# A change to a kernel

A Trainium2 kernel in Tile. Each change is traced through the code before it is run; then its result is given, and at the end why.

## The kernel

This version passes the check below. Parts that the changes do not touch are left out, as marked.

~~~python
from contextlib import ExitStack
import concourse.bass as bass
import concourse.tile as tile
from concourse import mybir
from concourse.masks import make_identity
from concourse._compat import with_exitstack
F32 = mybir.dt.float32
BF16 = mybir.dt.bfloat16
I32 = mybir.dt.int32
I16 = mybir.dt.int16
AF = mybir.ActivationFunctionType
ALU = mybir.AluOpType
AX = mybir.AxisListType
PSUM = bass.MemoryType.PSUM
DRAM = bass.MemoryType.DRAM
P = 128
C = 256
H = W = 32
N = H * W
HALF = N // 2
NT = N // P
EPS = 1e-5
NH, KD, HD = 16, 16, 64
DH, HID = NH * HD, 1024
PW = W + 1
PF = 1152
NCH = PF // P
TR = PW * PW
CORNERS = [(0, 0), (0, 1), (1, 0), (1, 1)]
CB = 64
K2 = 9
G3, GC = 4, 32
GK = G3 * K2
# ... lines 34 to 37 left out
QP = N // 4
# ... lines 39 to 44 left out
COL, NCOL = {}, 0
for _name, _n in _COLS:
    COL[_name] = NCOL
    NCOL += _n
BN_L1A, BN_L1B, BN_L1C, BN_L3A, BN_L3B = 0, 1, 2, 4, 5
def interior(flat, rows=H, row0=0):
    o = (row0 + 1) * PW
    return flat[:, o : o + rows * PW].rearrange("c (r w) -> c r w", w=PW)[:, :, 1 : W + 1]
def tap(flat, t, rows, row0):
    o = (row0 + t // 3) * PW + t % 3
    return flat[:, o : o + rows * PW].rearrange("c (r w) -> c r w", w=PW)[:, :, 0:W]
def window(flat, sx, sy, rows=H, row0=0):
    o = (row0 + sy) * VW + sx
    return flat[:, o : o + rows * VW].rearrange("c (r w) -> c r w", w=VW)[:, :, 0:W]
def pixels(ap):
    return ap.rearrange("c (r w) -> c r w", w=W)
@with_exitstack
def conv_seq_kernel(ctx: ExitStack, tc: tile.TileContext, d: dict, out: bass.AP):
    nc = tc.nc
    x_in = d["x"]
    B = x_in.shape[0]
    const = ctx.enter_context(tc.tile_pool(name="const", bufs=1))
    dram = ctx.enter_context(tc.tile_pool(name="dram", bufs=1, space=DRAM))
    x = const.tile([P, 2, B, N], F32, name="x")
    for b in range(B):
        nc.sync.dma_start(x[:, :, b, :], x_in[b].rearrange("(t p) h w -> p t (h w)", p=P))
    ident = const.tile([P, P], F32, name="ident")
    make_identity(nc, ident)
    eps = const.tile([P, 1], F32, name="eps")
    nc.vector.memset(eps, EPS)
    vec = const.tile([P, NCOL], F32, name="vec")
    nc.scalar.dma_start(vec, d["vec"])
    def col(name, i=0, n=1, p=P):
        o = COL[name] + i
        return vec[:p, o : o + n]
    bn_s = const.tile([P, 7], F32, name="bn_s")
    bn_t = const.tile([P, 7], F32, name="bn_t")
    nc.scalar.activation(bn_s, col("bn_v", 0, 7), AF.Sqrt, bias=eps)
    nc.vector.reciprocal(bn_s, bn_s)
    nc.vector.tensor_mul(bn_s, bn_s, col("bn_g", 0, 7))
    nc.vector.tensor_mul(bn_t, bn_s, col("bn_m", 0, 7))
    nc.vector.tensor_sub(bn_t, col("bn_b", 0, 7), bn_t)
    shift_dcn = const.tile([P, 1], F32, name="shift_dcn")
    nc.vector.tensor_mul(shift_dcn, bn_s[:, BN_L1B : BN_L1B + 1], col("dcn_b"))
    nc.vector.tensor_add(shift_dcn, shift_dcn, bn_t[:, BN_L1B : BN_L1B + 1])
    shift_out = const.tile([P, 2], F32, name="shift_out")
    nc.vector.tensor_mul(shift_out, bn_s[:, BN_L3B : BN_L3B + 2], col("b_out", 0, 2))
    nc.vector.tensor_add(shift_out, shift_out, bn_t[:, BN_L3B : BN_L3B + 2])
    stats = const.tile([P, 3, 2, B * 2, 6], F32, name="stats")
    mv = const.tile([P, 3, 2, 2], F32, name="mv")
    def batch_norm(i, gamma, beta, pre=None):
        for t in range(2):
            nc.vector.bn_aggr(mv[:, i, t, :], stats[:, i, t, :, :].rearrange("p n s -> p (n s)"))
        mean, var = mv[:, i, :, 0], mv[:, i, :, 1]
        s = const.tile([P, 2], F32, name=f"norm_s{i}")
        t_ = const.tile([P, 2], F32, name=f"norm_t{i}")
        if pre is not None:
            nc.vector.tensor_mul(var, var, pre)
            nc.vector.tensor_mul(var, var, pre)
            nc.vector.tensor_mul(mean, mean, pre)
        nc.scalar.activation(s, var, AF.Sqrt, bias=eps)
        nc.vector.reciprocal(s, s)
        nc.vector.tensor_mul(s, s, gamma)
        nc.vector.tensor_mul(t_, mean, s)
        nc.vector.tensor_sub(t_, beta, t_)
# ... lines 110 to 115 stand in the diff
        wk = w.tile([P, 2, 256], F32, name="wk")
        for dst, name in ((wq, "wqT"), (wk, "wkT")):
# ... lines 118 to 124 stand in the diff
        bv = w.tile([P, 8], F32, name="bv")
        nc.scalar.dma_start(bv, d["bv"].rearrange("(t p) -> p t", p=P))
        bq4 = w.tile([P, 2], F32, name="bq4")
        bk = w.tile([P, 2], F32, name="bk")
        for dst, name in ((bq4, "bq"), (bk, "bk")):
            for c in range(4):
                src = d["vec"][:, COL[name] + c : COL[name] + c + 1].rearrange("(n r) o -> n r o", r=32)
                for j in range(4):
                    r0 = (c % 2) * 64 + j * KD
                    nc.scalar.dma_start(dst[r0 : r0 + KD, c // 2 : c // 2 + 1], src[j, 0:KD, :])
        nc.vector.tensor_scalar_mul(bq4, bq4, 4.0)
        row16 = w.tile([P, 1], F32, name="row16")
        nc.vector.tensor_add(row16, ident[:, 16:17], ident[:, 48:49])
        nc.vector.tensor_add(row16, row16, ident[:, 80:81])
        nc.vector.tensor_add(row16, row16, ident[:, 112:113])
        qs = [w.tile([P, N], F32, name=f"q{i}") for i in range(2)]
        ks = [w.tile([P, N], F32, name=f"k{i}") for i in range(2)]
        for i in range(2):
            nc.gpsimd.memset(qs[i], 0.0)
            nc.vector.tensor_copy(ks[i], row16.to_broadcast([P, N]))
        ones = w.tile([P, HD], F32, name="ones_a")
        nc.vector.memset(ones, 1.0)
        yp = s0.enter_context(tc.tile_pool(name="a_y", bufs=1))
        qp = s0.enter_context(tc.tile_pool(name="a_q", bufs=1))
        vp = s0.enter_context(tc.tile_pool(name="a_v", bufs=2))
        op = s0.enter_context(tc.tile_pool(name="a_o", bufs=4))
        ep = s0.enter_context(tc.tile_pool(name="a_e", bufs=6))
        ap = s0.enter_context(tc.tile_pool(name="a_t", bufs=4))
        sp = s0.enter_context(tc.tile_pool(name="a_s", bufs=2))
        ps_s = s0.enter_context(tc.tile_pool(name="ps_s", bufs=3, space=PSUM))
        ps_p = s0.enter_context(tc.tile_pool(name="ps_p", bufs=3, space=PSUM))
        ps_v = s0.enter_context(tc.tile_pool(name="ps_v", bufs=2, space=PSUM))
        for b in range(B):
# ... lines 158 to 160 left out
        s1, t1 = batch_norm(0, col("g1", 0, 2), col("b1", 0, 2))
        def bank():
            return ps_p.tile([P, 512], F32, name="pb")
        bpv = w.tile([P, 2], F32, name="bpv")
        for t in range(2):
            ps = bank()
            for i in range(8):
                nc.tensor.matmul(ps[:, 0:1], wp[:, i, t * P : (t + 1) * P], bv[:, i : i + 1], start=i == 0, stop=i == 7)
            nc.vector.tensor_add(bpv[:, t : t + 1], ps[:, 0:1], col("bp", t))
        ys, qus, vss, outs = {}, {}, {}, {}
        def normed(b, t):
            if t == 0:
                ys[b] = yp.tile([P, 2, N], F32, name="y")
            nc.vector.tensor_scalar(ys[b][:, t, :], x[:, t, b, :], s1[:, t : t + 1], t1[:, t : t + 1], ALU.mult, ALU.add)
        def project_qk(b, g2, i):
            if i == 0:
                qus[b, g2] = [qp.tile([P, N], F32, name=n) for n in ("qu", "ku")]
            which, h = ((0, 0), (1, 0), (1, 1), (0, 1))[i]
            wt, scale, bias = ((wq, 4.0, bq4), (wk, 1.0, bk))[which]
            cols = slice(h * HALF, (h + 1) * HALF)
            ps = bank()
            for t in range(2):
                nc.tensor.matmul(ps, wt[:, t, g2 * P : (g2 + 1) * P], ys[b][:, t, cols], start=t == 0, stop=t == 1)
            nc.scalar.activation(qus[b, g2][which][:, cols], ps, AF.Identity, bias=bias[:, g2 : g2 + 1], scale=scale)
        def spread(b, g):
            for u, dst in zip(qus[b, g // 2], (qs[g % 2], ks[g % 2])):
                for j in range(4):
                    r0 = (g % 2) * 64 + j * KD
                    nc.sync.dma_start(dst[32 * j : 32 * j + KD, :], u[r0 : r0 + KD, :])
        def project_v(b, g, i):
            if i == 0:
                vss[b, g] = vp.tile([P, NT, 256], F32, name="v")
            ps = bank()
            for mt in (2 * i, 2 * i + 1):
                for t in range(2):
                    nc.tensor.matmul(
                        ps[:, (mt % 2) * 256 : (mt % 2 + 1) * 256], ys[b][:, t, mt * P : (mt + 1) * P],
                        wv[:, t, g * 256 : (g + 1) * 256], start=t == 0, stop=t == 1,
                    )
            nc.scalar.copy(vss[b, g][:, 2 * i : 2 * i + 2, :], ps.rearrange("p (m c) -> p m c", c=256))
        maxima = {}
        def score_max(m, j, s):
            b, g, h = m
            q, k = qs[g % 2], ks[g % 2]
            if m not in maxima:
                maxima[m] = sp.tile([P, 4, 4, 2], F32, name="pm")
            qt, kh = s // 2, s % 2
            ps = bank()
            r = slice(32 * j, 32 * j + KD)
# ... lines 210 to 212 left out
        def enter_max(m):
            b, g, h = m
            nm = sp.tile([P, 32], F32, name="nm")
            nc.vector.memset(nm[:, 16:32], 0.0)
            nc.vector.tensor_reduce(
                nm[:, 0:16].rearrange("p (j q) -> p j q", q=4), maxima.pop(m).rearrange("p q j k -> p j q k"), AX.X, ALU.max, negate=True
            )
            line = sp.tile([32, P], F32, name="line")
# ... lines 221 to 225 left out
        es = {}
        def exps(m, kt, j):
            b, g, h = m
            q, k = qs[g % 2], ks[g % 2]
            if j % 2 == 0:
                es[m, kt, j // 2] = ep.tile([P, 2, HALF], F32, name="e")
            ps = ps_s.tile([P, HALF], F32, name="sc")
            r = slice(32 * j, 32 * j + 32)
            nc.tensor.matmul(ps, k[r, kt * P : (kt + 1) * P], q[r, h * HALF : (h + 1) * HALF], start=True, stop=True)
            nc.scalar.activation(es[m, kt, j // 2][:, j % 2, :], ps, AF.Exp)
        avs, sums = {}, {}
        def attend(m, kt, pair):
            b, g, h = m
            if kt == 0:
                avs[m, pair] = ps_v.tile([P, HALF], F32, name="av")
            av, e = avs[m, pair], es[m, kt, pair]
            for i in range(2):
                j = 2 * pair + i
                nc.tensor.matmul(
# ... lines 245 to 255 stand in the diff
                nc.scalar.copy(outs[b, g, pair][:, h * HALF : (h + 1) * HALF], avs.pop((m, pair)))
        rows = {}
        def total(m, pair):
            ps = bank()
            for i in range(2):
# ... lines 261 to 266 stand in the diff
        def scale(m, pair):
            b, g, h = m
            o = outs[b, g, pair][:, h * HALF : (h + 1) * HALF]
            nc.gpsimd.tensor_mul(o, rows.pop((m, pair)), o)
        def add_projected(b, g, t, h):
            ps = bank()
            for i in range(2):
# ... lines 274 to 278 left out
            if g == 0:
                nc.vector.scalar_tensor_tensor(xs, ps, bpv[:, t : t + 1], xs, ALU.add, ALU.add)
# ... lines 281 to 284 left out
        groups = [(b, g) for b in range(B) for g in range(4)]
        blocks = [(b, g, h) for b, g in groups for h in range(2)]
        nblk = len(blocks)
# ... lines 288 to 290 left out
        def plan(step, half, f, *args):
            work.setdefault((step, half), []).append(lambda: f(*args))
        for n, m in enumerate(blocks):
            b, g, h = m
            t0 = n * NT
            i = groups.index((b, g)) + 1
            nxt = groups[i] if i < len(groups) else None
            if nxt and h == 0:
                if nxt[1] % 2 == 0:
                    for i in range(4):
                        plan(t0 + i // 2, i % 2, project_qk, nxt[0], nxt[1] // 2, i)
                plan(t0 + (2 if nxt[1] % 2 == 0 else 0), 0, spread, *nxt)
# ... lines 303 to 319 stand in the diff
            for pair in range(2):
                for e in range(2):
                    if 0 <= t + 1 < steps:
                        exps(blocks[ne[0]], ne[1], 2 * pair + e)
                    if nm[0] < nblk:
                        score_max(blocks[nm[0]], 2 * (1 - pair) + e, nm[1])
                if 0 <= t < steps:
                    attend(blocks[t // NT], t % NT, pair)
                for f in work.pop((t, pair), ()):
                    f()
        with tc.manual_schedule(engines={mybir.EngineType.PE, mybir.EngineType.Activation, mybir.EngineType.DVE, mybir.EngineType.Pool}):
            for t in range(2):
                normed(0, t)
            for i in range(4):
                project_qk(0, 0, i)
            spread(0, 0)
            for i in range(4):
                project_v(0, 0, i)
            for t in range(-AHEAD, steps + 2 * NT):
                step(t)
            assert not work
    acc_d = dram.tile([B, P, 2, N], I16, name="acc_d")
# ... lines 342 to 371 stand in the diff
        ws = w.tile([P, 2, 9, C], BF16, name="ws")
        xbs = [w.tile([P, 2, PF], BF16, name=f"xb{i}") for i in range(2)]
# ... lines 374 to 402 stand in the diff
            nc.scalar.activation(ws[:, t], wf, AF.Sign)
            nc.scalar.activation(wf, wf, AF.Abs)
            size = w.tile([P, C], F32, name=f"size{t}")
            nc.vector.tensor_reduce(size, wf.rearrange("p k o -> p o k"), AX.X, ALU.add)
            return size
        def scale_signs(sizes):
            ps = bank()
            for o in range(2):
                for t in range(2):
                    nc.tensor.matmul(ps[:, o : o + 1], sizes[t][:, o * P : (o + 1) * P], ones, start=t == 0, stop=t == 1)
            nc.vector.tensor_scalar_mul(scaling, ps[:, 0:2], 1.0 / (9 * C))
        hids = {}
# ... lines 415 to 423 stand in the diff
            ps = po.tile([P, HALF], F32, name="po")
            for ht in range(8):
                nc.tensor.matmul(ps, w2[:, ht, t * P : (t + 1) * P], hids[b, h, ht], start=ht == 0, stop=ht == 7)
            xs = x[:, t, b, h * HALF : (h + 1) * HALF]
            nc.vector.scalar_tensor_tensor(xs, ps, col("bb2", t), xs, ALU.add, ALU.add)
        def corners(pool, wpool, pos, mask, npts, order):
            shape = [P, NT, npts, 2]
            nc.vector.tensor_scalar(pos, pos, -1.0, float(H), ALU.max, ALU.min)
            near = pool.tile(shape, I32, name="near")
            nc.vector.tensor_copy(near, pos)
# ... lines 434 to 436 left out
            nc.vector.tensor_tensor(over, low, pos, ALU.is_gt)
            nc.vector.tensor_sub(low, low, over)
            nc.vector.tensor_scalar_min(low, low, float(H - 1))
            hi = over
            nc.vector.tensor_sub(hi, pos, low)
            lo = pos
            nc.vector.tensor_scalar(lo, hi, -1.0, 1.0, ALU.mult, ALU.add)
            iy, ix = order
            cell = pool.tile([P, NT, npts], F32, name="cell")
            nc.vector.scalar_tensor_tensor(cell, low[:, :, :, iy], float(PW), low[:, :, :, ix], ALU.mult, ALU.add)
            wts = wpool.tile([P, NT, npts, 4], F32, name="wts")
            wm = pool.tile([P, NT, npts], F32, name="wm")
            for dy, wy in ((0, lo), (1, hi)):
                nc.vector.tensor_mul(wm, wy[:, :, :, iy], mask)
# ... lines 451 to 453 left out
        def write_table(dst, v, shift):
            nc.sync.dma_start(dst[0 : P - shift], v[shift:P, 0, :])
            body = dst[P - shift : (NCH - 1) * P - shift]
            nc.sync.dma_start(body.rearrange("(t p) c -> p t c", p=P), v[:, 1 : NCH - 1, :])
            tail = (NCH - 1) * P - shift
            nc.sync.dma_start(dst[tail:TR], v[0 : TR - tail, NCH - 1, :])
        tables, offs, wtss, idxs, gs, sts, xcs = {}, {}, {}, {}, {}, {}, {}
        def reduced(b):
            ps = bank()
# ... lines 463 to 505 stand in the diff
        def gather(b, t):
            g = gp.tile([P, K2, 4 * CB], F32, name="g")
            for k in range(K2):
                nc.gpsimd.indirect_dma_start(
                    out=g[:, k, :], out_offset=None, in_=tables[b],
                    in_offset=bass.IndirectOffsetOnAxis(ap=idxs[b][:, t, k : k + 1], axis=0),
# ... lines 512 to 550 stand in the diff
            h2 = h2s[b]
            pss = [bank() for _ in range(2)]
            for h in range(2):
                r = slice(h * CB, (h + 1) * CB)
                nc.tensor.matmul(pss[h], c3[r, t * P : (t + 1) * P], h2[r, :], start=True, stop=True)
            i = BN_L1C + t
            for h in range(2):
                xs = x[:, t, b, h * HALF : (h + 1) * HALF]
                nc.vector.scalar_tensor_tensor(xs, pss[h], bn_s[:, i : i + 1], xs, ALU.mult, ALU.add)
            xs = x[:, t, b, :]
            nc.scalar.activation(xs, xs, AF.Relu, bias=bn_t[:, i : i + 1])
        def sign(b):
# ... lines 563 to 569 stand in the diff
                    nc.tensor.matmul(
                        ps, ws[:, t, k, o * P : (o + 1) * P], tap(xbs[b % 2][:, t, :], k, H // 2, h * H // 2),
                        start=n == 0, stop=n == 17,
# ... lines 573 to 611 stand in the diff
    with ExitStack() as s3_:
        w = s3_.enter_context(tc.tile_pool(name="d_w", bufs=1))
        wc = w.tile([P, 2, 9, P], F32, name="wc")
        nc.sync.dma_start(wc, d["l3_wcv1"].rearrange("(t p) k o -> p t k o", p=P))
        winp = w.tile([P, P], F32, name="winp")
        nc.sync.dma_start(winp, d["l3_winp"])
        wout = w.tile([P, C], F32, name="wout")
        nc.sync.dma_start(wout, d["l3_wout"])
        binp = w.tile([P, 1], F32, name="binp")
        nc.sync.dma_start(binp, d["l3_binp"].unsqueeze(1))
# ... lines 622 to 627 left out
        for src, dst in ((wom0, wom), (bom0, bom)):
            for i in range(2):
                nc.vector.tensor_copy(
                    dst[:, i * GK : (i + 1) * GK].rearrange("p (k g) -> p g k", g=G3),
                    src[:, i : 2 * GK : 2].rearrange("p (g k) -> p g k", k=K2),
                )
            nc.vector.tensor_copy(
                dst[:, 2 * GK :].rearrange("p (k g) -> p g k", g=G3), src[:, 2 * GK :].rearrange("p (g k) -> p g k", k=K2),
            )
        center = w.tile([P, P], F32, name="center")
        nc.vector.tensor_scalar_add(center, ident, -1.0 / P)
# ... lines 639 to 643 left out
        nc.vector.tensor_copy(identb, ident)
        xpad = w.tile([P, 2, PF], F32, name="xpad")
        nc.gpsimd.memset(xpad, 0.0)
        h3s = [w.tile([P, PF], F32, name=f"h3_{i}") for i in range(2)]
# ... lines 648 to 650 left out
        largest = w.tile([P, B], F32, name="largest")
        sb = s3_.enter_context(tc.tile_pool(name="d_sb", bufs=2))
        one = s3_.enter_context(tc.tile_pool(name="d_one", bufs=1))
        gp = s3_.enter_context(tc.tile_pool(name="d_g", bufs=4))
        pp = s3_.enter_context(tc.tile_pool(name="d_ps", bufs=2, space=PSUM))
        pw = s3_.enter_context(tc.tile_pool(name="d_pw", bufs=2, space=PSUM))
        pa = s3_.enter_context(tc.tile_pool(name="d_pa", bufs=1, space=PSUM))
        def bank3():
            return pp.tile([P, 512], F32, name="ps")
        group = w.tile([P, G3], F32, name="group")
        nc.vector.tensor_reduce(group, ident.rearrange("p (g c) -> p g c", c=GC), AX.X, ALU.add)
        sel = w.tile([SR, SB, P], BF16, name="sel")
        for s in range(SB):
            spread = sb.tile([P, SB, 3, G3], F32, name="spread")
            nc.vector.memset(spread, 0.0)
            nc.vector.tensor_copy(spread[:, s], group.unsqueeze(1).to_broadcast([P, 3, G3]))
            ps = bank3()
            nc.tensor.transpose(ps[:SR, :P], spread.rearrange("p s q g -> p (s q g)"), ident)
            nc.vector.tensor_copy(sel[:, s, :], ps[:SR, :P])
        def front(b):
            ac = sb.tile([P, 2, N], I16, name="ac")
            nc.sync.dma_start(ac, acc_d[b])
            for t in range(2):
                xs = x[:, t, b, :]
                nc.vector.scalar_tensor_tensor(xs, ac[:, t, :], s3[:, t : t + 1], xs, ALU.mult, ALU.add)
                nc.vector.tensor_scalar_add(xs, xs, t3[:, t : t + 1])
                nc.scalar.copy(interior(xpad[:, t, :]), pixels(xs))
            h3, v3 = h3s[b % 2], v3s[b % 2]
            for h in range(2):
                ps = bank3()
                n = 0
                for t in range(2):
                    for k in range(9):
                        nc.tensor.matmul(
                            ps, wc[:, t, k, :], tap(xpad[:, t, :], k, H // 2, h * H // 2), start=n == 0, stop=n == 17,
                        )
                        n += 1
                nc.scalar.activation(
                    interior(h3, H // 2, h * H // 2), pixels(ps), AF.Silu,
                    bias=bn_t[:, BN_L3A : BN_L3A + 1], scale=bn_s[:, BN_L3A : BN_L3A + 1],
                )
            for h in range(2):
# ... lines 693 to 704 stand in the diff
                ps = bank3()
                nc.tensor.matmul(ps, center, dw[:, cols], start=True, stop=True)
                nc.scalar.copy(ce[:, cols], ps)
                nc.scalar.activation(sq[:, cols], ps, AF.Square)
            ps = bank3()
            for j in range(4):
                nc.tensor.matmul(ps[32 * j : 32 * j + 32, :QP], mean_w, sq[:, j * QP : (j + 1) * QP], start=True, stop=True)
            rs = one.tile([P, QP], F32, name="rs")
            nc.scalar.activation(rs, ps[:, :QP], AF.Sqrt, bias=eps)
            nc.vector.reciprocal(rs, rs)
            for j in range(4):
                ps = bank3()
                nc.tensor.matmul(ps[:, :QP], ones3[32 * j : 32 * j + 1, :], rs[32 * j : 32 * j + 1, :], start=True, stop=True)
                cols = slice(j * QP, (j + 1) * QP)
                nc.vector.tensor_mul(ce[:, cols], ps[:, :QP], ce[:, cols])
            ge = dw
            nc.scalar.activation(ge, ce, AF.Gelu, bias=col("ln_b"), scale=col("ln_g"))
            om = one.tile([P, NT, 3 * GK], F32, name="om")
            for h in range(2):
# ... lines 724 to 728 left out
                nc.vector.tensor_add(
                    om[:, 4 * h : 4 * h + 4, :], ps[:, :432].rearrange("p (t o) -> p t o", o=108),
                    bom.unsqueeze(1).to_broadcast([P, 4, 108]),
                )
            off = om[:, :, : 2 * GK]
            hat = one.tile([P, 3, NT, 2 * GK], F32, name="hat")
            nc.scalar.activation(hat[:, 0], off, AF.Relu, scale=-1.0)
            nc.scalar.activation(hat[:, 2], off, AF.Relu)
            nc.scalar.activation(hat[:, 1], off, AF.Abs)
            nc.vector.tensor_reduce(largest[:, b : b + 1], hat[:, 1].rearrange("p t o -> p (t o)"), AX.X, ALU.max)
            nc.vector.tensor_scalar(hat[:, 1], hat[:, 1], -1.0, 1.0, ALU.mult, ALU.add)
            mt = om[:, :, 2 * GK :].rearrange("p t (k g) -> p t k g", g=G3)
            top = one.tile([P, NT, G3], F32, name="top")
            mask = one.tile([P, NT, GK], F32, name="mask")
            mk = mask.rearrange("p t (k g) -> p t k g", g=G3)
            tb = top.unsqueeze(2).to_broadcast([P, NT, K2, G3])
            nc.vector.tensor_reduce(top, mt.rearrange("p t k g -> p t g k"), AX.X, ALU.max)
            nc.vector.tensor_sub(mk, mt, tb)
            nc.scalar.activation(mask, mask, AF.Exp)
            nc.vector.tensor_reduce(top, mk.rearrange("p t k g -> p t g k"), AX.X, ALU.add)
            nc.vector.reciprocal(top, top)
            nc.vector.tensor_mul(mk, mk, tb)
            ws = one.tile([P, NT, 5, 5 * G3], F32, name="ws")
            nc.vector.memset(ws, 0.0)
            mx = one.tile([P, 3, NT, GK], F32, name="mx")
            nc.vector.tensor_mul(mx, hat[:, :, :, :GK], mask.unsqueeze(1).to_broadcast([P, 3, NT, GK]))
            for i in range(3):
                pt = one.tile([P, 3, NT, GK], F32, name="pt", bufs=2)
                nc.vector.tensor_mul(pt, hat[:, :, :, GK:], mx[:, i].unsqueeze(1).to_broadcast([P, 3, NT, GK]))
# ... lines 758 to 760 left out
            parts = one.tile([P, NT, 25, 3, G3], BF16, name="parts")
# ... lines 762 to 770 left out
                ps = pp.tile([P, N], BF16, name="ps")
# ... lines 772 to 775 left out
        def back(b, v3, wT):
            acc = pa.tile([P, N], F32, name="acc")
            part = sb.tile([P, N], F32, name="part")
            on_pe = [s for s in range(25) if s % 5 in (1, 3)]
            on_pool = [s for s in range(25) if s not in on_pe]
            held = None
            for s in range(25):
                i, r = divmod(s, SB)
                k = SR if i < 2 else 300 - 2 * SR
                ps = pw.tile([P, N], F32, name="pw")
                for h in range(2):
                    cols = slice(h * HALF, (h + 1) * HALF)
# ... lines 788 to 790 left out
                if s in on_pe:
                    for h in range(2):
                        cols = slice(h * HALF, (h + 1) * HALF)
                        nc.tensor.matmul(acc[:, cols], ident, pr[:, cols], start=s == on_pe[0], stop=s == on_pe[-1])
                elif s == on_pool[0]:
                    held = pr
# ... lines 797 to 801 left out
            for h in range(2):
                cols = slice(h * HALF, (h + 1) * HALF)
# ... lines 804 to 812 left out
        for b in range(B):
            nxt = front(b + 1) if b + 1 < B else None
# ... lines 815 to 818 left out
        ps = bank3()
# ... lines 820 to 825 left out
    with tc.If(nc.values_load(flag[0:1, 0:1]) > 0):
        with ExitStack() as s3_:
# ... lines 828 to 842 left out
            grid = w.tile([P, NT, GK, 2], F32, name="grid3")
# ... lines 844 to 853 left out
            sb = s3_.enter_context(tc.tile_pool(name="d_sb", bufs=2))
            one = s3_.enter_context(tc.tile_pool(name="d_one", bufs=1))
# ... lines 856 to 858 left out
                return pp.tile([P, 512], F32, name="ps")
            def l3_front(b):
# ... lines 861 to 863 left out
                for h in range(2):
# ... lines 865 to 872 left out
                    nc.scalar.activation(
                        interior(h3, H // 2, h * H // 2), pixels(ps), AF.Silu,
                        bias=bn_t[:, BN_L3A : BN_L3A + 1], scale=bn_s[:, BN_L3A : BN_L3A + 1],
                    )
                v = sb.tile([P, NCH, P], F32, name="v3")
                for c0 in range(0, NCH, 4):
                    c1_ = min(c0 + 4, NCH)
                    ps = bank3()
                    for ch in range(c0, c1_):
                        dst = ps[:, (ch - c0) * P : (ch - c0 + 1) * P]
# ... lines 883 to 885 left out
                table = dram.tile([G3 * TR, 4 * GC], F32, name=f"table3_{b}")
# ... lines 887 to 889 left out
                dw = one.tile([P, N], F32, name="dw")
# ... lines 891 to 895 left out
                for h in range(2):
                    cols = slice(h * HALF, (h + 1) * HALF)
# ... lines 898 to 919 left out
                mask = one.tile([P, NT, GK], F32, name="mask")
# ... lines 921 to 933 left out
                pos = one.tile([P, NT, GK, 2], F32, name="pos")
# ... lines 935 to 939 left out
            def l3_back(b, table, idx, wts):
                for h in range(2):
                    psT = bank3()
                    for tt in range(4):
                        t = 4 * h + tt
                        o = sb.tile([P, G3, GC], F32, name="o")
                        for g in range(G3):
# ... lines 947 to 952 left out
                            gv = gt.rearrange("p k (q c) -> p (k q) c", c=GC)
                            wt = wts[:, t, g * K2 : (g + 1) * K2, :].rearrange("p k q -> p (k q)")
# ... lines 955 to 974 left out
def _layout(inputs):
# ... lines 976 to 986 left out
    def cols(a, n):
# ... lines 988 to 1040 left out
~~~

## The check

Each version is built for the chip and then run in the instruction-level simulator with its race detector on. The run must end, and the outputs must be finite and agree with the reference within bounds. A version can fail by a data race, a semaphore race, a deadlock, NaN or inf, wrong values, a read of memory that it has not written, or a refusal by the build. The simulator fills memory that was never written with NaN and refuses most reads of bytes that still belong to an earlier tile. Tile gives a tile its slot at its first write; tiles of one tag take their slots in the order in which the code first writes them, while other ready work may be reordered; a deadlock over slots is found when the kernel is built.

## Change 1, to the kernel above

~~~diff
--- before.py
+++ after.py
@@ -110,6 +110,7 @@
         if pre is not None:
             nc.vector.tensor_mul(s, s, pre)
         return s, t_
+    wide = const.tile([P, 2, HID], F32, name="wide")
     with ExitStack() as s0:
         w = s0.enter_context(tc.tile_pool(name="a_w", bufs=1))
         wq = w.tile([P, 2, 256], F32, name="wq")
@@ -118,7 +119,7 @@
             src = d[name].rearrange("(t p) (n r) -> p t n r", p=P, r=32)
             for t in range(2):
                 nc.sync.dma_start(dst[:, t, :].rearrange("p (n r) -> p n r", r=KD), src[:, t, :, 0:KD])
-        wv = w.tile([P, 2, DH], F32, name="wv")
+        wv = wide
         nc.sync.dma_start(wv, d["wvT"].rearrange("(t p) o -> p t o", p=P))
         wp = w.tile([P, 8, C], F32, name="wp")
         nc.sync.dma_start(wp, d["wpT"].rearrange("(t p) o -> p t o", p=P))
@@ -245,11 +246,12 @@
                     av[i * HD : (i + 1) * HD, :], vss[b, g][:, kt, j * HD : (j + 1) * HD], e[:, i, :],
                     start=kt == 0, stop=kt == NT - 1,
                 )
+            eng = nc.vector if m == blocks[-1] and pair else nc.gpsimd
             if kt == 1:
                 sums[m, pair] = ap.tile([P, 2, HALF], F32, name="esum")
-                nc.gpsimd.tensor_add(sums[m, pair], es.pop((m, 0, pair)), es.pop((m, 1, pair)))
+                eng.tensor_add(sums[m, pair], es.pop((m, 0, pair)), es.pop((m, 1, pair)))
             elif kt > 1:
-                nc.gpsimd.tensor_add(sums[m, pair], sums[m, pair], es.pop((m, kt, pair)))
+                eng.tensor_add(sums[m, pair], sums[m, pair], es.pop((m, kt, pair)))
             if kt == NT - 1:
                 if h == 0:
                     outs[b, g, pair] = op.tile([P, N], F32, name="o")
@@ -261,6 +263,14 @@
                 nc.tensor.matmul(ps[i * HD : (i + 1) * HD, :], ones, sums[m, pair][:, i, :], start=True, stop=True)
             rows[m, pair] = sp.tile([P, HALF], F32, name="r")
             nc.scalar.copy(rows[m, pair], ps)
+        def total_at_once(m, pair):
+            ps = bank()
+            for i in range(2):
+                nc.tensor.matmul(ps[i * HD : (i + 1) * HD, :], ones, sums[m, pair][:, i, :], start=True, stop=True)
+            rows[m, pair] = sp.tile([P, HALF], F32, name="r")
+            for i in range(4):
+                cols = slice(i * P, (i + 1) * P)
+                nc.vector.reciprocal(rows[m, pair][:, cols], ps[:, cols])
         def invert(m, pair, i):
             r = rows[m, pair][:, i * P : (i + 1) * P]
             nc.vector.reciprocal(r, r)
@@ -303,17 +313,24 @@
             if nxt:
                 for i in range(2):
                     plan(t0 + 4 + i, 0, project_v, *nxt, 2 * h + i)
+                if h == 1 and nxt == groups[-1]:
+                    plan(t0 + 6, 0, nc.sync.dma_start, wide, d["w1T"].rearrange("(t p) o -> p t o", p=P))
                 if h == 1 and nxt[1] == 3 and nxt[0] + 1 < B:
                     for t in range(2):
                         plan(t0 + 6 + t, 0, normed, nxt[0] + 1, t)
             t1_ = t0 + NT
             for pair in range(2):
-                plan(t1_ + 2 + pair, 0, total, m, pair)
-                for i in range(4):
-                    plan(t1_ + 3 + pair + i // 2, i % 2, invert, m, pair, i)
+                if m == blocks[-1]:
+                    plan(t1_, 0, total_at_once, m, pair)
+                else:
+                    plan(t1_ + 2 + pair, 0, total, m, pair)
+                    for i in range(4):
+                        plan(t1_ + 3 + pair + i // 2, i % 2, invert, m, pair, i)
                 plan(t1_ + 5 + pair, 0, scale, m, pair)
             for t in range(2):
                 plan(t1_ + (7, 10)[t], 1, add_projected, b, g, t, h)
+            if m == blocks[-1]:
+                plan(t1_ + 1, 0, nc.scalar.activation, w.tile([P, 1], F32, name="root"), eps, AF.Sqrt)
             plan(t1_ - AHEAD, 0, enter_max, m)
         def step(t):
             ne, nm = divmod(t + 1, NT), divmod(t + AHEAD, NT)
@@ -342,30 +359,34 @@
     scaling = const.tile([P, 2], F32, name="scaling")
     with ExitStack() as s1_:
         w = s1_.enter_context(tc.tile_pool(name="b_w", bufs=1))
-        w1 = w.tile([P, 2, HID], F32, name="w1")
-        nc.sync.dma_start(w1, d["w1T"].rearrange("(t p) o -> p t o", p=P))
+        w1 = wide
         w2 = w.tile([P, 8, C], F32, name="w2")
         nc.sync.dma_start(w2, d["w2T"].rearrange("(t p) o -> p t o", p=P))
         c1 = w.tile([P, 2, CB], F32, name="c1")
         nc.sync.dma_start(c1, d["l1_w1T"].rearrange("(t p) o -> p t o", p=P))
-        woff = w.tile([CB, 9, 32], F32, name="woff")
+        woff = w.tile([P, 6, 32], F32, name="woff")
         nc.gpsimd.memset(woff, 0.0)
-        nc.sync.dma_start(woff[:, :, 0:27], d["l1_woff"])
-        boff = w.tile([CB, 1], F32, name="boff")
+        for ky in range(3):
+            for h in range(2):
+                nc.sync.dma_start(woff[h * CB : (h + 1) * CB, ky, 0:27], d["l1_woff"][:, 3 * ky + h, :])
+        nc.sync.dma_start(woff[0:CB, 3:6, 0:27], d["l1_woff"][:, 2:9:3, :])
+        boff = w.tile([P, 1], F32, name="boff")
         nc.gpsimd.memset(boff, 0.0)
+        for i in range(4):
+            nc.sync.dma_start(boff[32 * i : 32 * i + 27, :], d["vec"][0:27, COL["boff"] : COL["boff"] + 1])
         c3 = w.tile([P, C], F32, name="c3")
         twice = w.tile([P, 4], F32, name="twice")
         for h in range(2):
             nc.sync.dma_start(c3[h * CB : (h + 1) * CB, :], d["l1_w3T"])
-            nc.sync.dma_start(boff[32 * h : 32 * h + 27, :], d["vec"][0:27, COL["boff"] : COL["boff"] + 1])
             for i, (src, j) in enumerate(((bn_s, BN_L1A), (bn_t, BN_L1A), (bn_s, BN_L1B), (shift_dcn, 0))):
                 nc.scalar.copy(twice[h * CB : (h + 1) * CB, i : i + 1], src[:CB, j : j + 1])
         wd = w.tile([P, 5, CB], F32, name="wd")
         nc.sync.dma_start(wd[:, 0:4, :], d["l1_w2"][0:512].rearrange("(t p) o -> p t o", p=P))
-        nc.sync.dma_start(wd[0:CB, 4, :], d["l1_w2"][512:576])
+        for h in range(2):
+            nc.sync.dma_start(wd[h * CB : (h + 1) * CB, 4, :], d["l1_w2"][512:576])
         grid = w.tile([P, NT, K2, 2], F32, name="grid1")
         nc.sync.dma_start(grid, d["grid1"])
-        h1 = w.tile([CB, PF], F32, name="h1")
+        h1 = w.tile([P, PF], F32, name="h1")
         nc.gpsimd.memset(h1, 0.0)
         ones = w.tile([P, 1], F32, name="ones")
         nc.vector.memset(ones, 1.0)
@@ -374,29 +395,23 @@
         for t in xbs:
             nc.gpsimd.memset(t, 0.0)
         sb = s1_.enter_context(tc.tile_pool(name="b_sb", bufs=2))
-        hp = s1_.enter_context(tc.tile_pool(name="b_h", bufs=12))
+        hp = s1_.enter_context(tc.tile_pool(name="b_h", bufs=10))
         one = s1_.enter_context(tc.tile_pool(name="b_one", bufs=1))
         gp = s1_.enter_context(tc.tile_pool(name="b_g", bufs=3))
         pm = s1_.enter_context(tc.tile_pool(name="b_pm", bufs=2, space=PSUM))
         po = s1_.enter_context(tc.tile_pool(name="b_po", bufs=1, space=PSUM))
         pl = s1_.enter_context(tc.tile_pool(name="b_pl", bufs=3, space=PSUM))
-        px = s1_.enter_context(tc.tile_pool(name="b_px", bufs=1, space=PSUM))
+        pw = s1_.enter_context(tc.tile_pool(name="b_pw", bufs=1, space=PSUM))
         pc = s1_.enter_context(tc.tile_pool(name="b_pc", bufs=1, space=PSUM))
         def bank():
             return pl.tile([P, 512], F32, name="pl")
-        def fold_norm():
-            s2, t2 = batch_norm(1, col("g2", 0, 2), col("b2", 0, 2))
-            ps = bank()
-            for ht in range(8):
-                for t in range(2):
-                    nc.tensor.matmul(
-                        ps[:, ht : ht + 1], w1[:, t, ht * P : (ht + 1) * P], t2[:, t : t + 1], start=t == 0, stop=t == 1,
-                    )
-            bb1 = w.tile([P, 8], F32, name="bb1")
-            nc.vector.tensor_add(bb1, ps[:, 0:8], col("bb1", 0, 8))
-            for t in range(2):
-                nc.vector.tensor_scalar_mul(w1[:, t, :], w1[:, t, :], s2[:, t : t + 1])
-            return bb1
+        near_p = pw.tile([P, 512], F32, name="near_p")
+        ys = {}
+        def normed(b, h):
+            ys[b, h] = sb.tile([P, 2, HALF], F32, name="y")
+            cols = slice(h * HALF, (h + 1) * HALF)
+            for t in range(2):
+                nc.vector.tensor_scalar(ys[b, h][:, t, :], x[:, t, b, cols], s2[:, t : t + 1], t2[:, t : t + 1], ALU.mult, ALU.add)
         def signs(t):
             wf = gp.tile([P, 9, C], F32, name="g")
             nc.sync.dma_start(wf, d["l2_w"][t * P : (t + 1) * P])
@@ -415,9 +430,9 @@
         def hidden(b, h, ht):
             ps = pm.tile([P, HALF], F32, name="pm")
             for t in range(2):
-                nc.tensor.matmul(ps, w1[:, t, ht * P : (ht + 1) * P], x[:, t, b, h * HALF : (h + 1) * HALF], start=t == 0, stop=t == 1)
+                nc.tensor.matmul(ps, w1[:, t, ht * P : (ht + 1) * P], ys[b, h][:, t, :], start=t == 0, stop=t == 1)
             hh = hp.tile([P, HALF], F32, name="hid")
-            nc.scalar.activation(hh, ps, AF.Relu, bias=bb1[:, ht : ht + 1])
+            nc.scalar.activation(hh, ps, AF.Relu, bias=col("bb1", ht))
             nc.vector.tensor_scalar_min(hh, hh, 6.0)
             hids[b, h, ht] = hh
         def mlp_out(b, h, t):
@@ -463,43 +478,45 @@
             for t in range(2):
                 for h in range(2):
                     nc.tensor.matmul(ps[h * CB : (h + 1) * CB, :], c1[:, t, :], x[:, t, b, h * HALF : (h + 1) * HALF], start=t == 0, stop=t == 1)
-            for h in range(2):
-                r = slice(h * CB, (h + 1) * CB)
-                nc.scalar.activation(
-                    interior(h1, H // 2, h * H // 2), pixels(ps[r, :]), AF.Relu, bias=twice[r, 1:2], scale=twice[r, 0:1],
-                )
+            for s in range(2):
+                for h in range(2):
+                    r = slice(h * CB, (h + 1) * CB)
+                    o = (h * H // 2 + 1) * PW - s
+                    dst = h1[s * CB : (s + 1) * CB, o : o + H // 2 * PW].rearrange("c (r w) -> c r w", w=PW)[:, :, 1 : W + 1]
+                    nc.scalar.activation(dst, pixels(ps[r, :]), AF.Relu, bias=twice[r, 1:2], scale=twice[r, 0:1])
         def table(b):
             v = one.tile([P, NCH, CB], F32, name="v1")
             for c0, c1_ in ((0, 8), (8, NCH)):
                 ps = bank()
                 for ch in range(c0, c1_):
-                    nc.tensor.transpose(ps[:, (ch - c0) * CB : (ch - c0 + 1) * CB], h1[:, ch * P : (ch + 1) * P], ident[:CB, :CB])
+                    nc.tensor.transpose(ps[:, (ch - c0) * CB : (ch - c0 + 1) * CB], h1[:CB, ch * P : (ch + 1) * P], ident[:CB, :CB])
                 nc.scalar.copy(v[:, c0:c1_, :].rearrange("p a c -> p (a c)"), ps[:, : (c1_ - c0) * CB])
             tables[b] = dram.tile([TR, 4 * CB], F32, name=f"table1_{b}")
             for i, (dy, dx) in enumerate(CORNERS):
                 write_table(tables[b][:, i * CB : (i + 1) * CB], v, dy * PW + dx)
         def offsets(b):
-            offc = one.tile([CB, HALF], F32, name="offc")
-            ps = bank()
-            for k in range(9):
-                for h in range(2):
+            offc = one.tile([P, QP], F32, name="offc")
+            ps = bank()
+            for i in range(6):
+                r = P if i < 3 else CB
+                for q in range(4):
                     nc.tensor.matmul(
-                        ps[32 * h : 32 * h + 32, :], woff[:, k, :], tap(h1, k, H // 2, h * H // 2), start=k == 0, stop=k == 8,
+                        ps[32 * q : 32 * q + 32, :QP], woff[:r, i, :], tap(h1[:r, :], 3 * (i % 3) + (0 if i < 3 else 2), H // 4, q * H // 4),
+                        start=i == 0, stop=i == 5,
                     )
-            nc.scalar.activation(offc, ps[:CB, :], AF.Identity, bias=boff)
+            nc.scalar.activation(offc, ps[:, :QP], AF.Identity, bias=boff)
             offs[b] = offc
         def places(b):
             offc = offs.pop(b)
             ps = bank()
-            for t in range(4):
-                nc.tensor.transpose(ps[:, t * CB : (t + 1) * CB], offc[:, t * P : (t + 1) * P], ident[:CB, :CB])
+            for i in range(2):
+                nc.tensor.transpose(ps[:, i * P : (i + 1) * P], offc[:, i * P : (i + 1) * P], ident)
             mask = one.tile([P, NT, K2], F32, name="mask")
             pos = one.tile([P, NT, K2, 2], F32, name="pos")
-            for h in range(2):
-                off = ps[:, : 4 * CB].rearrange("p (t o) -> p t o", o=CB)[:, :, 32 * h : 32 * h + 27]
-                ts = slice(4 * h, 4 * h + 4)
-                nc.scalar.activation(mask[:, ts, :], off[:, :, 18:27], AF.Sigmoid)
-                nc.vector.tensor_add(pos[:, ts], off[:, :, 0:18].rearrange("p t (k i) -> p t k i", i=2), grid[:, ts])
+            for i in range(2):
+                off = ps[:, i * P : (i + 1) * P].rearrange("p (q o) -> p q o", o=32)
+                nc.scalar.activation(mask[:, i::2, :], off[:, :, 18:27], AF.Sigmoid)
+                nc.vector.tensor_add(pos[:, i::2], off[:, :, 0:18].rearrange("p q (k i) -> p q k i", i=2), grid[:, i::2])
             cell, wtss[b] = corners(one, sb, pos, mask, K2, (0, 1))
             idxs[b] = sb.tile([P, NT, K2], I32, name="idx")
             nc.vector.tensor_scalar_add(idxs[b], cell, float(PW + 1))
@@ -512,39 +529,49 @@
                 )
             gs[b, t] = g
         samps = {}
-        def sample(b, t):
-            g = gs.pop((b, t))
-            gv = g.rearrange("p k (q c) -> p (k q) c", c=CB)
-            wt = wtss[b][:, t].rearrange("p k q -> p (k q)").unsqueeze(2).to_broadcast([P, K2 * 4, CB])
-            nc.vector.tensor_mul(gv, gv, wt)
-            nc.vector.tensor_add(g[:, :, 0 : 2 * CB], g[:, :, 0 : 2 * CB], g[:, :, 2 * CB :])
-            s = sb.tile([P, K2, CB], F32, name="samp")
-            nc.vector.tensor_add(s, g[:, :, 0:CB], g[:, :, CB : 2 * CB])
-            samps[b, t] = s
-        def turn(b, t):
-            sf = samps.pop((b, t)).rearrange("p k c -> p (k c)")
-            if t == 0:
-                sts[b] = one.tile([P, 5, N], F32, name="st")
-            st = sts[b]
-            ps = bank()
-            for i in range(4):
-                nc.tensor.transpose(ps[:, i * P : (i + 1) * P], sf[:, i * P : (i + 1) * P], ident)
-            if t % 4 == 0:
-                xcs[b] = px.tile([P, HALF], F32, name="px")
-            nc.tensor.transpose(xcs[b][:CB, (t % 4) * P : (t % 4 + 1) * P], sf[:, 512:576], ident)
-            nc.scalar.copy(st[:, 0:4, t * P : (t + 1) * P], ps.rearrange("p (i n) -> p i n", n=P))
-            if t % 4 == 3:
-                nc.scalar.copy(st[:CB, 4, (t // 4) * HALF : (t // 4 + 1) * HALF], xcs.pop(b)[:CB, :])
+        def near_weights(b, t):
+            nc.scalar.copy(near_p[:, t % 2 * 36 : t % 2 * 36 + 36], wtss[b][:, t].rearrange("p k q -> p (k q)"))
+        def sample(b, t, part):
+            k0, k1 = ((0, 5), (5, 9))[part]
+            n = k1 - k0
+            if t % 2 == 0 and part == 0:
+                samps[b] = sb.tile([P, 2, K2, CB], F32, name="samp")
+            g = gs[b, t]
+            wt = near_p[:, t % 2 * 36 : t % 2 * 36 + 36].rearrange("p (k q) -> p k q", q=4)
+            s = samps[b][:, t % 2, k0:k1, :]
+            held = near_p[:, 72 : 72 + n * CB].rearrange("p (k c) -> p k c", c=CB)
+            for q in range(4):
+                nc.vector.tensor_mul(
+                    held if q else s, g[:, k0:k1, q * CB : (q + 1) * CB], wt[:, k0:k1, q : q + 1].to_broadcast([P, n, CB]),
+                )
+                if q:
+                    nc.vector.tensor_add(s, s, held)
+            if part == 1:
+                gs.pop((b, t))
+        def turn(b, u):
+            sf = samps.pop(b).rearrange("p t k c -> p t (k c)")
+            if u == 0:
+                sts[b] = one.tile([P, 4, N], F32, name="st"), one.tile([P, HALF], F32, name="st8")
+            st, st8 = sts[b]
+            last = bank()
+            r8 = slice(u // 2 * CB, (u // 2 + 1) * CB)
+            for j in range(2):
+                t = 2 * u + j
+                ps = bank()
+                for i in range(4):
+                    nc.tensor.transpose(ps[:, i * P : (i + 1) * P], sf[:, j, i * P : (i + 1) * P], ident)
+                nc.tensor.transpose(last[r8, j * P : (j + 1) * P], sf[:, j, 512:576], ident)
+                nc.scalar.copy(st[:, 0:4, t * P : (t + 1) * P], ps.rearrange("p (i n) -> p i n", n=P))
+            nc.scalar.copy(st8[r8, u % 2 * 2 * P : (u % 2 + 1) * 2 * P], last[r8, 0 : 2 * P])
         h2s = {}
         def contract(b):
-            st = sts.pop(b)
+            st, st8 = sts.pop(b)
             ps = bank()
             for i in range(5):
-                r = P if i < 4 else CB
                 for h in range(2):
-                    nc.tensor.matmul(
-                        ps[h * CB : (h + 1) * CB, :], wd[:r, i, :], st[:r, i, h * HALF : (h + 1) * HALF], start=i == 0, stop=i == 4,
-                    )
+                    r = slice(0, P) if i < 4 else slice(h * CB, (h + 1) * CB)
+                    v = st[:, i, h * HALF : (h + 1) * HALF] if i < 4 else st8[r, :]
+                    nc.tensor.matmul(ps[h * CB : (h + 1) * CB, :], wd[r, i, :], v, start=i == 0, stop=i == 4)
             h2s[b] = one.tile([P, HALF], F32, name="h2")
             nc.scalar.activation(h2s[b], ps, AF.Relu, bias=twice[:, 3:4], scale=twice[:, 2:3])
         def expand(b, t):
@@ -563,7 +590,7 @@
             for t in range(2):
                 nc.scalar.activation(interior(xbs[b % 2][:, t, :]), pixels(x[:, t, b, :]), AF.Sign)
         def convolve(b, o, h):
-            ps = pc.tile([P, HALF], F32, name="pc")
+            ps = pc.tile([P, HALF], F32, name="pc") if b < B - 1 or h == 0 else bank()
             n = 0
             for t in range(2):
                 for k in range(9):
@@ -573,39 +600,54 @@
                     )
                     n += 1
             nc.vector.bn_stats(stats[:, 2, o, 2 * b + h, :], ps)
-            ac = sb.tile([P, HALF], I16, name="ac", bufs=3)
+            ac = sb.tile([P, HALF], I16, name="ac")
             nc.scalar.copy(ac, ps)
             nc.sync.dma_start(acc_d[b, :, o, h * HALF : (h + 1) * HALF], ac)
-        PERIOD = 102.0
         pieces = []
         def at(time, f, *args):
             pieces.append((time, len(pieces), lambda: f(*args)))
+        GATHER = 92.5
         for b in range(B):
-            t0 = b * PERIOD
+            t0, f = (67.0 * b, 1.0) if b < 2 else (135 + 96.5 * (b - 2), 1.35)
+            if b:
+                at(t0 - 8, normed, b, 0)
+                at(t0 + f * 16, normed, b, 1)
             for i in range(8):
-                at(t0 + 3.5 * i, hidden, b, 0, i)
-                at(t0 + 28 + 3.5 * i, hidden, b, 1, i)
-            for t in range(2):
-                at(t0 + 34 + 7 * t, mlp_out, b, 0, t)
-                at(t0 + 60 + 4 * t, mlp_out, b, 1, t)
-            at(t0 + 69, reduced, b)
-            at(t0 + 72, offsets, b)
-            at(t0 + 74, table, b)
-            at(t0 + 77, places, b)
+                at(t0 + f * 2.8 * i, hidden, b, 0, i)
+                at(t0 + f * (23 + 2.8 * i), hidden, b, 1, i)
+            for t in range(2):
+                at(t0 + f * (28 + 6 * t), mlp_out, b, 0, t)
+                at(t0 + f * (49 + 4 * t), mlp_out, b, 1, t)
+            t1 = t0 + f * 57
+            at(t1, reduced, b)
+            at(t1 + 2.5, table, b)
+            at(t1 + 3, offsets, b)
+            at(t1 + 6, places, b)
+            g0 = 72 + GATHER * b
             for t in range(NT):
-                at(t0 + 80 + 0.01 * t, gather, b, t)
-                at(t0 + 106 + 12.8 * t, sample, b, t)
-                at(t0 + 115 + 12.8 * t, turn, b, t)
-            at(t0 + 207, contract, b)
-            for t in range(2):
-                at(t0 + 212 + 4 * t, expand, b, t)
-            at(t0 + 217, sign, b)
+                at(t1 + 7 + 0.01 * t, gather, b, t)
+                ts = g0 + GATHER / NT * (t + 1) + 4
+                at(ts - 2, near_weights, b, t)
+                at(ts, sample, b, t, 0)
+                at(ts + 3.5, sample, b, t, 1)
+                if t % 2:
+                    at(ts + 9, turn, b, t // 2)
+            g1 = g0 + GATHER + 4
+            at(g1 + 11, contract, b)
+            for t in range(2):
+                at(g1 + 14 + 4 * t, expand, b, t)
+            tc0, dt = (345 + 105 * b, 26) if b < 4 else (705 + 30 * (b - 4), 7) if b < B - 1 else (g1 + 24, 4)
+            at(tc0 - 3, sign, b)
             for i, (o, h) in enumerate(((0, 0), (0, 1), (1, 0), (1, 1))):
-                at(t0 + 226 + (20 if b < B - 1 else 4) * i, convolve, b, o, h)
+                at(tc0 + dt * i, convolve, b, o, h)
         with tc.manual_schedule(engines={mybir.EngineType.PE, mybir.EngineType.Activation, mybir.EngineType.DVE, mybir.EngineType.Pool}):
-            bb1 = fold_norm()
-            sizes = [signs(t) for t in range(2)]
-            at(50.0, scale_signs, sizes)
+            s2, t2 = batch_norm(1, col("g2", 0, 2), col("b2", 0, 2))
+            for h in range(2):
+                normed(0, h)
+            sizes = []
+            for t in range(2):
+                at(24.0 + 8 * t, lambda t=t: sizes.append(signs(t)))
+            at(50.0, lambda: scale_signs(sizes))
             for _, _, f in sorted(pieces, key=lambda p: p[:2]):
                 f()
         s3, t3 = batch_norm(2, col("gamma", 0, 2), col("beta", 0, 2), pre=scaling)
@@ -693,12 +735,12 @@
                 ps = bank3()
                 nc.tensor.matmul(ps, winp, tap(h3, 4, H // 2, h * H // 2), start=True, stop=True)
                 nc.scalar.activation(window(v3, 2, 2, H // 2, h * H // 2), pixels(ps), AF.Identity, bias=binp)
-            dw = one.tile([P, N], F32, name="dw")
+            dw = wide[:, 0, :]
             dwv = pixels(dw)
             nc.vector.tensor_scalar(dwv, tap(h3, 0, H, 0), col("w_dw", 0), col("b_dw"), ALU.mult, ALU.add)
             for k in range(1, 9):
                 nc.vector.scalar_tensor_tensor(dwv, tap(h3, k, H, 0), col("w_dw", k), dwv, ALU.mult, ALU.add)
-            ce = one.tile([P, N], F32, name="ce")
+            ce = wide[:, 1, :]
             sq = one.tile([P, N], F32, name="sq")
             for h in range(2):
                 cols = slice(h * HALF, (h + 1) * HALF)
~~~

### Trace

1. Hunks in order.
 - `wide`, const, [P,2,1024] F32, 8192 B per partition; `wv = wide`.
 - `attend`: the last block's pair 1 sums go to VectorE.
 - `total_at_once`: one `bank()`, one `r` tile of `sp`, four reciprocals.
 - Plan: w1 load into `wide` at `t0 + 6`; last block uses `total_at_once`; a one-element Sqrt into `root`.
 - Phase b setup: `w1 = wide`; `woff` [P,6,32]; `boff` [P,1]; `wd` slot 4 doubled; `h1` [P,PF].
 - Pools: `hp` 12 -> 10; PSUM `px` out, `pw` in, with `near_p`; `fold_norm` replaced by `normed`.
 - `hidden` reads `ys`; `reduced` writes a shifted copy; `offsets`, `places` work in quarters.
 - `near_weights`, `sample`, `turn`, `contract` redone with `st`, `st8`; last-image `convolve` borrows `bank()`; `ac` loses bufs=3.
 - New time table. Phase d: `dw`, `ce` in `wide`.

2. `wide`. Does the w1 load overwrite wv before its last use? The last `project_v` pieces, for `groups[-1]`, are planned at t0+4 and t0+5 with `2 * h + i` = 2, 3; the load is planned at `t0 + 6` and is traced after them. It is the same tile, so the write-after-read wait exists. Later, `dw` and `ce` are halves of the same tile, traced after all `hidden` reads, and HID = N = 1024. Closed.

3. Last block's tail. `attend` at step t1_-1 finishes `sums`; `total_at_once` runs at t1_. The `r` tiles of the preceding block are popped by `scale` at its t1_+5 and +6, that is 3 and 2 steps before this t1_. Two slots serve two pairs. VectorE reads one PSUM input and writes SBUF, which is legal. Closed.

4. `reduced` and `offsets`. With s=1, `o = (h * H // 2 + 1) * PW - 1`, so upper partitions hold column c+1 at column c. For i=0..2 the tap is 3i: lower half kx=0, upper half kx=1, matching `l1_woff[:, 3 * ky + h, :]`. For i=3..5 the tap is 3(i%3)+2 on 64 rows, matching `2:9:3`. The upper taps only touch shifted padding that the memset zeroed. The last quarter ends at (24+2)*33+2+264 = 1124 <= 1152. Each q has its own 32-partition quadrant, and per the Trainium skill's PSUM page a first matmul clears only the quadrants it writes, so four interleaved groups keep their sums. Closed.

5. `places`. Transposed column 32q+o of part i is pixel tile 2q+i; `mask[:, i::2, :]` and `grid[:, i::2]` select exactly those. The `boff` rows 32i..32i+26 are loaded, and the rest are zero from the memset. Closed.

6. `near_p` and `sample`. Columns 0-71 hold weights and 72 to at most 391 hold products, inside one bank. PSUM banks: 2+1+3+1+1 = 8. `tensor_mul` has g in SBUF and wt in PSUM; `tensor_add` has s in SBUF and held in PSUM: one PSUM tensor input each. ScalarE writes and VectorE accesses of the bank are serialised by tracked dependencies. `samps[b]` is replaced at sample(b, 2u+2, 0), 11.56 after ts(2u+1), while `turn` pops at +9. Closed.

7. `contract`, i=4. h=0 uses rows 0-63 into partitions 0-63; h=1 uses rows 64-127 into partitions 64-127 of the same bank. Do different row tiles collide? The PSUM page measured the error for one bank x quadrant, and the quadrants here differ; it also quotes a vendor guide that forbids different row tiles on one bank at once. A possible hazard, left open.

8. `hp` with 10 slots. Live `hid` tiles: `mlp_out(b, 0, 1)` is the last reader of hids[b,0,*]. The table puts hidden(b,1,i) at f*(23+2.8i): 23, 25.8, 28.6, 31.4, then mlp_out(b,0,1) at f*34. That is 8+4 = 12 tiles written before the releasing matmuls in trace order. The old table (28+3.5i against 41) also gave 8+4 = 12, and had 12 slots. Now the ScalarE Relu of hidden(b,1,2), the 11th tile, must wait for mlp_out(b,0,1) on TensorE. Can TensorE get there?

9. Trip b=0. After hidden(1,2) at 28.6, TensorE has hidden(1,3) at 31.4 and mlp_out(0,0,1) at 34; `signs` at 32 has no TensorE work. The two `pm` slots take (1,2) and (1,3), since the Relus of (1,0) and (1,1) are not blocked. `po` is released by VectorE's piece at 28, ahead of the blocked min at 28.6. TensorE reaches mlp_out, and the wait clears.

10. Trip b=1, t0=67: hidden(1,2) at 95.6, mlp_out(1,0,1) at 101. Between them lie hidden(1,3) at 98.4, near_weights(0,1) at 97.1 and a sample at 99.1; the first turn is at 108.1. No added TensorE work, so this clears too.

11. Trip b=2, t0=135, f=1.35:
 - mlp_out(2,0,0): 135+37.8 = 172.8
 - hidden(2,1,2): 135+38.61 = 173.61
 - hidden(2,1,3): 177.39
 - turn(0,3): ts = 72+92.5+4 = 168.5, plus 9 = 177.5
 - contract(0): g1 = 168.5, plus 11 = 179.5
 - mlp_out(2,0,1): 135+45.9 = 180.9

12. Queues under `manual_schedule`, with PE and Activation both in its set. ScalarE stands at the Relu of hidden(2,1,2): the ten slots hold (2,0,0..7), (2,1,0), (2,1,1), and the first release needs mlp_out(2,0,1). Behind it in ScalarE order are the copies of turn(0,3), `nc.scalar.copy(st[:, 0:4, t * P : (t + 1) * P], ...)` and the copy into `st8`. TensorE runs turn(0,3), then contract(0), which reads `st[:, i, h * HALF : (h + 1) * HALF]`; for h=1 this includes t=6,7, written only by those copies. contract(0) also needs a `pl` slot, and all three hold turn's two `ps` and `last`, awaiting the same copies. mlp_out(2,0,1) stands behind contract(0).

13. Could any link give? A third `pm` tile is not involved. Renaming slots cannot help, because all of image 1's hid tiles are already counted as free. B is not printed, but branches for `b < 4`, `b - 4` and `b < B - 1` imply well over three images. `manual_schedule` has both ScalarE and TensorE issue their instructions in the order in which the kernel wrote them, so neither engine can pass its head. The cycle is: Relu of (2,1,2) -> mlp_out(2,0,1) -> contract(0) -> turn(0,3) copies -> Relu of (2,1,2).

14. Remaining places. `st` is reused by turn(b,0) at g0+36.1, after contract(b-1) at g0+15. Gathers 3..7 wait on Pool for samples that depend on earlier Pool work only. Weight tiles of image b-2 are finished long before places(b). These close.

15. Ranking: the slot cycle at image 2 follows from fixed orders on every schedule and is met while the build assigns slots; the row-tile question of step 7 is only possible and comes later. The forecast is a deadlock through `hp` at 10 buffers.

Verdict before the run: it deadlocks (chance of passing: 9 in 100).

### Result

The version deadlocked.

~~~text
DeadlockException: Deadlock detected!
Tile hid_22275 (needed by I-22276, InstActivation from kernel.py::435) is waiting for a slot of tag 'hid' (without tag= or offset=, a tile's tag is its name) of pool 'b_h' (bufs=10); all of that tag's slots are held by hid_22133, hid_22146, hid_22152, hid_22166, hid_22179, hid_22185, hid_22219, hid_22232, hid_22238, hid_22252.
Tile pl_22301 (needed by I-22302, InstMatmult from kernel.py::574) is waiting for a slot of tag 'pl' (without tag= or offset=, a tile's tag is its name) of pool 'b_pl' (bufs=3); all of that tag's slots are held by pl_22284, pl_22285, pl_22292.
Tile g_21965 (needed by I-21968, InstDMACopy from kernel.py::526) is waiting for a slot of tag 'g' (without tag= or offset=, a tile's tag is its name) of pool 'b_g' (bufs=3); all of that tag's slots are held by g_21881, g_21909, g_21937.
If the tiles on a line above must be live at the same time, raise bufs= for their tag or give some of them another tag.
  line 1079, in kernel: with tile.TileContext(nc) as tc:
~~~

## Trying a fix

Steps 8, 11 and 12 found this: hid_22275 (line 435) is hidden(2,1,2)'s eleventh tile, pl_22301 (line 574) is contract(0), and g_21965 (line 526) is a gather behind stalled VectorE samples. mlp_out(b,0,1) must precede hidden(b,1,2). Separately, sign(5) at 732 precedes convolve(3,1,1) at 738.

~~~diff
--- before.py
+++ after.py
@@ -617,5 +617,5 @@
                 at(t0 + f * (23 + 2.8 * i), hidden, b, 1, i)
             for t in range(2):
-                at(t0 + f * (28 + 6 * t), mlp_out, b, 0, t)
+                at(t0 + f * (22 + 6 * t), mlp_out, b, 0, t)
                 at(t0 + f * (49 + 4 * t), mlp_out, b, 1, t)
             t1 = t0 + f * 57
@@ -637,5 +637,5 @@
             for t in range(2):
                 at(g1 + 14 + 4 * t, expand, b, t)
-            tc0, dt = (345 + 105 * b, 26) if b < 4 else (705 + 30 * (b - 4), 7) if b < B - 1 else (g1 + 24, 4)
+            tc0, dt = (345 + 105 * b, 23) if b < 4 else (705 + 30 * (b - 4), 7) if b < B - 1 else (g1 + 24, 4)
             at(tc0 - 3, sign, b)
             for i, (o, h) in enumerate(((0, 0), (0, 1), (1, 0), (1, 1))):
~~~

mlp_out falls at 22 and 28, before hidden(b,1,2) at 28.6: exactly ten hid tiles live, and every release is traced earlier. Space is unchanged. With B likely 8, sign(5) would overwrite xbs[1] before image 3's last convolution; spacing 23 ends that at 729, before 732. Gathers wait only on samples fed by earlier gathers. The main remaining risk is step 7's row tiles, or another fault the deadlock hid. Chance of passing: 80 in 100.

The patched version was refused by the build.

~~~text
DOES NOT COMPILE: (Matmult: I-22194)Source Kernel "kernel:"File "kernel.py",line 563 [INTERNAL_ERROR] [NCC_IBIR151] PSUM partition on transpose matrix multiplication outputs must be 0, got partition 64 instead!
[cut]
~~~

### A second try, on top of the first

The deadlock is gone: the build now gets as far as I-22194 at line 563 and shows a refusal that the deadlock hid. NCC_IBIR151 says that a transpose's PSUM output must start at partition 0 and got 64. In turn, r8 is slice(u // 2 * CB, (u // 2 + 1) * CB), which is 64 to 128 for u = 2 and 3, and the change writes transpose(last[r8, ...]) there. The other transposes, to ps, start at 0. The upper half of st8 is still wanted by contract's row slice for h = 1. So the transposes have to land in last[:CB], and the ScalarE copy has to carry them to st8[r8], as reduced already carries one half of ps to the other half of h1.

~~~diff
--- before.py
+++ after.py
@@ -561,7 +561,7 @@
                 for i in range(4):
                     nc.tensor.transpose(ps[:, i * P : (i + 1) * P], sf[:, j, i * P : (i + 1) * P], ident)
-                nc.tensor.transpose(last[r8, j * P : (j + 1) * P], sf[:, j, 512:576], ident)
+                nc.tensor.transpose(last[:CB, j * P : (j + 1) * P], sf[:, j, 512:576], ident)
                 nc.scalar.copy(st[:, 0:4, t * P : (t + 1) * P], ps.rearrange("p (i n) -> p i n", n=P))
-            nc.scalar.copy(st8[r8, u % 2 * 2 * P : (u % 2 + 1) * 2 * P], last[r8, 0 : 2 * P])
+            nc.scalar.copy(st8[r8, u % 2 * 2 * P : (u % 2 + 1) * 2 * P], last[:CB, 0 : 2 * P])
         h2s = {}
         def contract(b):
~~~

Every transpose in turn now starts at partition 0, and st8 receives the same 64 rows and 256 columns per call. Each call takes a fresh last tile, written in columns 0 to 255 before the copy reads them. No tile, slot or order changes. The shifted copy from partitions 0-63 to 64-127 has a precedent in reduced. What remains is contract's row halves in one bank, in different quadrants, and anything the simulator has yet to see. Chance of passing: 82 in 100.

The patched version passed the check.

The run confirms that both patches together build and agree with the reference; nothing was run on a chip. They cure the deadlock and the refusal. The later placing of the half-0 `mlp_out` calls and the convolution spacing of 26 are given up; for the deadlock, delaying `hidden(b, 1, i)` from i = 2 until after `mlp_out(b, 0, 1)` would also do. "mlp_out(b,0,1) must precede hidden(b,1,2)" is too strict: images 0 and 1 clear without it, as steps 9 and 10 find. "Gathers wait only on samples fed by earlier gathers" is false: samples also need ScalarE's `near_weights`. The run does not show that spacing 26 would fail: B is not printed, and "With B likely 8" and `sign(5)` at 732 guess at it.

## Why change 1 failed

The first rule comes from the code: under `manual_schedule`, the work that frees a tile's slot must not itself wait, through engine orders, data or other slots, on the instruction that waits for that slot. Before the change `hp` had 12 slots for the 8 + 4 tiles traced up to the releasing `mlp_out`, so the order of `turn` and `contract` against it did not matter.

The second rule comes from the build: a float32 transpose on TensorE, such as this one, has to write PSUM from partition 0. Before the change `turn` wrote `xcs[b][:CB, ...]`, which starts there, and `st` took its last 64 rows at partition 0 as well. Packing those rows into both halves of `st8` moved the transpose's output too, where only the copy may shift partitions.

On a chip. The build stops while the instructions are being ordered, so no program exists and nothing reaches a chip.

The trace in hindsight. The forecast of a deadlock was right, and steps 11 and 12 decided it. The trace missed the second fault: no step asks at which partition the transposes into `last` start. Step 14 is false in "samples that depend on earlier Pool work only": `sample` is VectorE work and reads `near_p`, which `near_weights` writes by `nc.scalar.copy` (for image 1, tile 0 at 178.06), behind the held Relu. So gathers of image 1 likely stall too, as the `g` line shows. Step 13 guessed the image count, since B is not printed; a cycle at image 2 needs only three images, so the deadlock does not show that there are well over three. The row-tile doubt of step 7 stays open: the patched version keeps that `contract` form, and its pass settles nothing about the chip.

To carry over. When a pool's `bufs` drops or a hand-written time table moves under `manual_schedule`, count the tiles traced before the first releasing call. If they exceed the slots, check for each image whether any work ahead of that release on its engine needs something queued behind the instruction that waits for the slot. When rows are packed into upper partitions, check that each transpose still writes from partition 0.
